# A change to a kernel

A Trainium2 kernel in raw Bass. Each change is traced through the code before it is run; then its result is given, and at the end why.

## The inputs

From the reference program:

~~~python
kernel_name = 'mk_decoder_postln_d1_seqx_r8_6158b8'
~~~

The reference program's inputs, by name, type and shape:

~~~text
x: float32 [32, 64, 128]
ctx_1024: float32 [32, 64, 128]
L0_attn_in_proj_w: float32 [384, 128]
L0_attn_in_proj_b: float32 [384]
L0_attn_out_proj_w: float32 [128, 128]
L0_attn_out_proj_b: float32 [128]
L0_xattn_Wq: float32 [128, 128]
L0_xattn_bq: float32 [128]
L0_xattn_Wk: float32 [128, 128]
L0_xattn_bk: float32 [128]
L0_xattn_Wv: float32 [128, 128]
L0_xattn_bv: float32 [128]
L0_xattn_Wo: float32 [128, 128]
L0_xattn_bo: float32 [128]
L0_ffn_sW1: float32 [1, 128, 512]
L0_ffn_sb1: float32 [1, 512]
L0_ffn_sW2: float32 [1, 512, 128]
L0_ffn_sb2: float32 [1, 128]
L0_ffn_rW1: float32 [15, 128, 256]
L0_ffn_rb1: float32 [15, 256]
L0_ffn_rW2: float32 [15, 256, 128]
L0_ffn_rb2: float32 [15, 128]
L0_ffn_gW: float32 [128, 15]
L0_ffn_gb: float32 [15]
~~~

## The kernel

This version passes the check below. Parts that the changes do not touch are left out, as marked.

~~~python
from contextlib import ExitStack
import concourse.bass as bass
from concourse import mybir
F32 = mybir.dt.float32
I32 = mybir.dt.int32
BF16 = mybir.dt.bfloat16
ALU = mybir.AluOpType
ACT = mybir.ActivationFunctionType
AX_X = mybir.AxisListType.X
P = 128
E = 128
S, B = 32, 64
T = S * B
NG = T // P
NC = 4
# ... lines 16 to 19 left out
EPS = 1e-5
# ... lines 21 to 32 left out
NE = 15
FE = 256
NX = NE + 2
TOPK = 3
EW = FE + 2 * E + 2
ROOM = T + P
NT = (TOPK * T + NE * (P - 1)) // P
TABLE = NT + -NT % 4
NL = NC + 2
RUNS = NL * NE
SOON = (NC - 1) * 4 * TOPK
NB = 8
NY = 4
# ... lines 46 to 52 left out
def build(nc, x_t, x_n, ctx_k, ctx_v, w_pack, c_pack, b_row, e_w, e_b2, g_w, g_b, k_row, out):
# ... lines 54 to 56 left out
    y_srt = nc.dram_tensor("y_srt", [NT * P, E], I32).ap()
    with ExitStack() as ctx:
        def sb(name, shape, dt=F32):
            return ctx.enter_context(nc.sbuf_tensor(name, shape, dt))
        def sem(name):
            return ctx.enter_context(nc.semaphore(name))
        psum = ctx.enter_context(nc.psum_tensor("psum", [P, 8 * 512], F32))
        bank = [psum[:, 512 * i:512 * i + 512] for i in range(8)]
# ... lines 65 to 80 left out
        probs = sb("probs", [P, 3, 512])
# ... lines 82 to 97 left out
        expert_w = sb("expert_w", [P, NX, EW])
# ... lines 99 to 104 left out
        ends = sb("ends", [P, NE], I32)
        gate_cols = sb("gate_cols", [P, NG, TOPK])
        route_in = sb("route_in", [P, 4, NE + 8])
        route_exp = sb("route_exp", [P, 4, NE + TOPK])
# ... lines 109 to 111 left out
        slot = sb("slot", [P, NG * TOPK], mybir.dt.uint32)
        totals = sb("totals", [P, NL, NE])
        more_sum = sb("more_sum", [P, NL + 1, NE])
        run_end = sb("run_end", [P, NL, NE])
# ... lines 116 to 118 left out
        t_data = sb("t_data", [P, 32], I32)
        late_f = sb("late_f", [1, LATE])
        used_f = sb("used_f", [1, NC + 1, TABLE // 2])
        done_at = sb("done_at", [1, NC + 1])
        half_most = sb("half_most", [1, 2])
        run_off = sb("run_off", [P, NL, NE])
        y_slot = sb("y_slot", [P, NG * TOPK], mybir.dt.uint32)
        t_late = sb("t_late", [1, LATE], I32)
        t_landed = sb("t_landed", [1, NC + 1, NY], I32)
# ... lines 128 to 137 left out
        mean_var3 = probs[:, 2, NG * 6:NG * 8].rearrange("p (g a) -> p g a", g=NG)
        rstd3 = probs[:, 2, NG * 8:NG * 9]
        nmean3 = probs[:, 2, NG * 9:NG * 10]
        var_eps3 = probs[:, 2, NG * 10:NG * 11]
        newton3 = probs[:, 2, NG * 11:NG * 12]
        selected = probs[:, 0, 0:4 * TOPK * NE].rearrange("p (a b) -> p a b", b=NE)
        gates = probs[:, 1, 0:NG * (NE + 1)].rearrange("p (g e) -> p g e", g=NG)
        ctx_room = expert_w[:, 0:6, 0:512]
# ... lines 146 to 153 left out
        o = NG * TOPK * P
# ... lines 155 to 158 left out
        one_hot = v_blocks_room[:, o:o + NG * TOPK * NE].rearrange("p (c n e) -> p c n e", c=NC, e=NE)
        o += NG * TOPK * NE
        mapped = v_blocks_room[:, o:o + 12 * 3 * NE].rearrange("p (n a e) -> p n a e", a=3, e=NE)
        o += 12 * 3 * NE
        moved = v_blocks_room[:, o:o + 36].rearrange("p (n a) -> p n a", a=3)
        o += 36
        y_map = v_blocks_room[:, o:o + NC * 3 * NE].rearrange("p (c a e) -> p c a e", a=3, e=NE)
# ... lines 166 to 174 left out
        x2T = ctxT_k[:, :, :, :].rearrange("p o a b -> p (o a b)")
        gatesT = ctx_kv_room[:, 3072:3072 + 2 * P].rearrange("p (a b) -> p a b", a=2)
        h_shared = [xT[:, :].rearrange("p (a b c) -> p a b c", a=2, b=2),
# ... lines 178 to 180 left out
        x_tile = k_heads_room[:, 0:NB * E].rearrange("p (a b) -> p a b", a=NB)
        o = NB * E
# ... lines 183 to 186 left out
        y_tile = k_heads_room[:, o:o + NB * E].rearrange("p (a b) -> p a b", a=NB)
# ... lines 188 to 239 left out
        s_routed = sem("s_routed")
# ... lines 241 to 250 left out
        s_landed = sem("s_landed")
        s_x_tile = [sem(f"s_x_tile{k}") for k in range(NB)]
# ... lines 253 to 257 left out
        s_tile_out = sem("s_tile_out")
        s_y_tile = sem("s_y_tile")
        s_y_stored = [sem(f"s_y_stored{k}") for k in range(NY)]
        s_y_got = [sem(f"s_y_got{c}") for c in range(NC - 1)]
# ... lines 262 to 267 stand in the diff
        s_nmean3 = sem("s_nmean3")
        s_gates = sem("s_gates")
        s_gates_turned = sem("s_gates_turned")
        s_gatesT = sem("s_gatesT")
        s_acc = sem("s_acc")
# ... lines 273 to 275 left out
        s_ln3 = sem("s_ln3")
# ... lines 277 to 315 left out
        SCALE1 = float(D) ** -0.5
        SCALE2 = float(E) ** -0.5
        CTX_EARLY = 5
        LAST_BANK = (7, 1, 2, 3)
# ... lines 320 to 326 stand in the diff
        def tile_weights(t):
            return stage[:, t % NS, :]
        def shared_bank(k, a):
            return bank[2 * (k % 2) + a]
# ... lines 331 to 334 left out
        def _(sp):
# ... lines 336 to 387 left out
            sp.dma_start(expert_w[:, :, :], e_w.rearrange("x p f -> p x f")).then_inc(s_expert_w, 16)
# ... lines 389 to 391 left out
            for e in range(0, NE, 4):
                k = min(4, NE - e)
                ends_of = nc.values_load_multi_w_load_instructions(
                    ends[0:1, e:e + k], engines=[SP], min_val=0, max_val=NE * ROOM - P,
                    skip_runtime_bounds_check_because="an expert has room for every token")[1]
                for j in range(k):
                    sp.dma_start(x_srt[bass.ds(ends_of[j], P), :], pad[:, :]).then_inc(s_filled, 16)
            late_rows = 16 * (1 + TOPK * NG - SOON)
            sp.wait_ge(s_late, 1)
            def rows_of(k):
                return sp.value_load(t_late[0:1, k:k + 1], min_val=16, max_val=late_rows)
            def x_row_of(t):
                return nc.values_load_multi_w_load_instructions(
                    tile_of(t, 0), engines=[SP], min_val=0, max_val=NE * ROOM,
                    skip_runtime_bounds_check_because="the table ends at the last tile's row")[1]
            def x_loaded(t, rows):
                if t < 4 * LATE:
                    if t % 4 == 0:
                        sp.wait_ge(s_late_rows, late_at)
# ... lines 411 to 422 stand in the diff
            sp.wait_ge(s_filled, 16 * (NE + 1))
            sp.wait_ge(s_scattered, 16 * (SOON - 1))
            for t in range(NB):
                if t == 4:
# ... lines 427 to 429 left out
            for t in range(NT):
                if t + NB < NT:
                    if t % 4 == 0:
                        if t + NB < 4 * LATE:
                            late_at = rows_of((t + NB) // 4)
# ... lines 435 to 442 stand in the diff
            sp.wait_ge(s_final_v, 1)
            store(sp, NC - 1, 3)
            sp.wait_ge(s_out, 16 * NC * PAIRS)
        @block.tensor
        def _(pe):
            pe.wait_ge(s_ones, 1)
            for _ in range(6):
                pe.matmul(bank[7][:, :], ones[:, :], ones[:, :].unsqueeze(1).broadcast_to([P, 4, P]), start=True, stop=True)
# ... lines 451 to 466 left out
            def proj_q(c):
# ... lines 468 to 470 left out
                first = P if c == 0 else 0
                pe.matmul(bank[0][:, first:512], weights[:, W_Q:W_Q + E], xT[:, 512 * c + first:512 * c + 512],
                          start=True, stop=True).then_inc(s_q_proj, 1)
            def proj_k(c):
# ... lines 475 to 477 left out
                first = P if c == 0 else 0
                pe.matmul(bank[1][:, first:512], weights[:, W_K:W_K + E], xT[:, 512 * c + first:512 * c + 512],
# ... lines 480 to 501 left out
            def subtract_max(g):
                pe.wait_ge(s_maxes, g + 1)
                pe.matmul(bank[2 + g % 2][:, :], neg_id[:, :], maxes[:, g % 2, :].unsqueeze(2).broadcast_to([P, 16, 32]),
# ... lines 505 to 589 left out
            def subtract_max2(p):
                pe.wait_ge(s_maxes2, p + 1)
                for k in range(2):
                    mm = pe.matmul(bank[2 * (p % 2) + k], neg_id[:, :], maxes2[:, p % 2, :].unsqueeze(1).unsqueeze(3).broadcast_to([P, 2, B, 4]),
# ... lines 594 to 639 left out
            def logits(c):
                bk = chain_bank(c, (s_logits_shifted, 2 * c + 1))
                for j in range(4):
                    g = 4 * c + j
                    mm = pe.matmul(bk[:, 16 * j:16 * j + NE], x2T[:, P * g:P * g + P], router_w[:, :], start=True, stop=True)
# ... lines 645 to 665 left out
            def shared_in(k):
# ... lines 667 to 671 left out
                if k >= 2:
                    pe.wait_ge(s_h_shared, 2 * (k - 1))
                for a in range(2):
                    pe.matmul(shared_bank(k, a), expert_w[:, NE + h, P * a:P * a + P], x2T[:, 512 * c:512 * c + 512],
# ... lines 676 to 684 stand in the diff
                    pe.wait_ge(s_h_shared, 4 * c + 4)
                    pe.wait_ge(s_gatesT, c // 2 + 1)
                    if c == 0:
                        pe.wait_ge(s_b2, 16)
                    if c == 1:
                        pe.wait_ge(s_acc, 1)
                    if c == 2:
                        pe.wait_ge(s_selected, NC - 1)
                    if c == NC - 1:
                        pe.wait_ge(s_ends, 2)
                        pe.wait_ge(s_landed, 1)
                    pe.matmul(bank[SHARED_BANK[c]][:, :], gatesT[:, c // 2, :], b2_blocks[:, c % 2, :], start=True, stop=False,
                              skip_group_check=True)
                o = bank[SHARED_BANK[c]][:, E * j:E * j + E]
                for k in range(2 * c, 2 * c + 2):
                    for a in range(2):
                        mm = pe.matmul(o, h_shared[c % 2][:, k % 2, a, P * j:P * j + P],
                                       expert_w[:, NE + k % 2, FE + E * a:FE + E * a + E], start=False,
                                       stop=(k % 2 == 1 and a == 1), skip_group_check=True)
                if j == 3:
                    mm.then_inc(s_shared_out, 1)
# ... lines 706 to 868 left out
            shared_out(0, 0)
            logits(3)
            shared_out(0, 1)
            shared_out(0, 2)
            ranks(3)
            shared_out(0, 3)
# ... lines 875 to 877 left out
            shared_out(1, 0)
            shared_out(1, 1)
            shared_out(1, 2)
            shared_out(1, 3)
            gates_turned(1)
            def tile_turned(t):
                pe.wait_ge(s_x_tile[t % NB], 16 * (t // NB + 1))
                if t >= 2:
                    pe.wait_ge(s_x_tileT, t - 1)
                pe.transpose(bank[t % 2][:, 0:P], x_tile[:, t % NB, :], ident).then_inc(s_tile_turned, 1)
# ... lines 888 to 896 left out
            def tile_out(t):
                pe.wait_ge(s_h_tile, t + 1)
                if t >= 2:
                    pe.wait_ge(s_y_tile, t - 1)
# ... lines 901 to 907 left out
            for i in range(NT + 2):
                if i < NT:
                    tile_turned(i)
                if 1 <= i < NT + 1:
                    tile_in(i - 1)
                if i == 2:
                    pe.wait_ge(s_acc, 2)
# ... lines 915 to 932 stand in the diff
            def q_masked(c):
                act.wait_ge(s_q_proj, c + 1)
                if c >= 2:
                    act.wait_ge(s_scores, 4 * (c - 1))
                first = 4 if c == 0 else 0
                for h in range(4):
                    a = act.activation(q_heads[:, c % 2, first:16, 32 * h:32 * h + 32],
                                       bank[0][:, :].rearrange("p (b s) -> p b s", s=S)[:, first:16, :], ACT.Identity,
# ... lines 941 to 971 left out
            def v_out(c):
                act.wait_ge(s_v_proj, c + 1)
                act.copy(v_rows[:, 4 * c:4 * c + 4, :].rearrange("p g e -> p (g e)"), bank[6 + c % 2][:, :]).then_inc(s_v_rows, 1)
            def x1T_by_octet(c):
                if c == NC - 1:
                    for j in range(4):
                        act.wait_ge(s_x1_turned, c + j + 1)
                        a = act.copy(x1T_out[:, c, :, j, :, :],
# ... lines 980 to 983 left out
                for n in range(2):
                    a = act.copy(x1T_out[:, c, n, :, :, :],
# ... lines 986 to 1024 left out
            def u2_out(p):
# ... lines 1026 to 1030 left out
                for b in range(2):
                    a = act.copy(dst[:, b, j, :, :, :],
                                 bank[6 + p % 2][:, 128 * b:128 * b + 128].rearrange("p (h j i) -> p h j i", h=2, j=16))
                a.then_inc(s_out_cols, 1)
            def x2T_out(c):
                act.wait_ge(s_x2_turned, c + 1)
                act.copy(x2T[:, 512 * c:512 * c + 512], bank[CHAIN_BANK[c]]).then_inc(s_x2T, 1)
# ... lines 1038 to 1045 left out
            def orT_out(c):
# ... lines 1047 to 1049 left out
                act.copy(o_rowsT[:, c % 2, :], bank[CHAIN_BANK[c]]).then_inc(s_o_rowsT, 1)
            def gates_out(h):
                act.wait_ge(s_gates_turned, h + 1)
                act.copy(gatesT[:, h, :], bank[7][:, P * h:P * h + P]).then_inc(s_gatesT, 1)
            def shared_gelu_late(n):
                k, a = 6 + n // 2, n % 2
# ... lines 1056 to 1062 stand in the diff
                    act.wait_ge(s_shared_psum, 2 * k + a + 1)
                    if k == 2 and a == 0:
                        act.wait_ge(s_out_rows, OCT)
                    if k >= 4 and a == 0:
                        act.wait_ge(s_shared_out, k // 2 - 1)
                    act.activation(h_shared[k // 2 % 2][:, k % 2, a, :], shared_bank(k, a), ACT.Gelu,
                                   bias=expert_w[:, NE + k % 2, EW - 2 + a:EW - 1 + a]).then_inc(s_h_shared, 1)
# ... lines 1070 to 1189 left out
            def applied3(first, count, half):
                act.wait_ge(s_nmean3, half)
                for g in range(first, first + count):
                    act.activation(acc[:, g, :], acc[:, g, :], ACT.Identity, bias=nmean3[:, g:g + 1],
                                   scale=rstd3[:, g:g + 1]).then_inc(s_final, 1)
            def root3(g0, g1, n):
                act.wait_ge(s_last_var, n)
                act.activation(rstd3[:, g0:g1], rstd3[:, g0:g1], ACT.Sqrt).then_inc(s_rstd3, 1)
            for i in range(NT + 1):
                if i < NT:
# ... lines 1200 to 1203 left out
                    for a in range(2):
                        ins = act.activation(h_tile[:, t % 2, a, :], bank[2 + t % 2][:, P * a:P * a + P], ACT.Gelu,
                                             bias=tile_weights(t)[:, EW - 2 + a:EW - 1 + a])
                    ins.then_inc(s_h_tile, 1)
                if i >= 1:
# ... lines 1209 to 1225 stand in the diff
            dve.memset(v_blocks[:, 0:B // 4, :].rearrange("p b e -> p (b e)"), 0.0).then_inc(s_v_zero, 1)
            dve.wait_ge(s_const, 16)
            dve.tensor_tensor(bias_q_masked[:, :], m_hg, bias_cols[:, 0:1].broadcast_to([P, 4]), ALU.mult)
            dve.tensor_tensor(bias_k_masked[:, :], m_h4, bias_cols[:, 1:2].broadcast_to([P, 4]), ALU.mult).then_inc(s_prep, 1)
            dve.memset(mean_var2[:, :, :, 2:3], EPS)
            dve.memset(more_sum[:, 0, :], 0.0)
# ... lines 1232 to 1234 left out
            dve.memset(run_data[:, 0, RUNS:RUNS + 1], float(NE * ROOM))
# ... lines 1236 to 1238 left out
            def k_masked_first():
                dve.wait_ge(s_prep, 2)
                dve.wait_ge(s_first_proj, 2)
                for h in range(4):
                    ins = dve.tensor_scalar(k_heads[:, 0, h, 0:P], bank[5][:, 0:P], m_h4[:, h:h + 1], bias_k_masked[:, h:h + 1],
                                            ALU.mult, ALU.add)
                ins.then_inc(s_k_start, 1)
                dve.wait_ge(s_k_proj, 1)
                for h in range(4):
                    ins = dve.tensor_scalar(k_heads[:, 0, h, P:512], bank[1][:, P:512], m_h4[:, h:h + 1],
                                            bias_k_masked[:, h:h + 1], ALU.mult, ALU.add)
                ins.then_inc(s_k_heads, 1)
            def ctx_out(i):
# ... lines 1252 to 1258 left out
                if h == 0:
                    dve.tensor_tensor(ctx_row[:, 0, :].rearrange("p (j h d) -> p j h d", j=16, h=4),
                                      bk.rearrange("p (h j d) -> p j h d", h=4, j=16),
                                      bias_rows[:, R_XK:R_XK + E].rearrange("p (j d) -> p j d", d=D).unsqueeze(2)
                                      .broadcast_to([P, 16, 4, D]), ALU.add).then_inc(s_ctx_row, 1)
                else:
                    dve.tensor_tensor(ctx_row[:, 1, :].rearrange("p (k d j) -> p k d j", k=2, d=D),
                                      bk.rearrange("p (k j d) -> p k d j", k=2, d=D),
                                      bias_rows[:, R_XV:R_XV + 2 * E].rearrange("p (j d) -> p d j", d=D).unsqueeze(1)
                                      .broadcast_to([P, 2, D, 32]), ALU.add).then_inc(s_ctx_row, 1)
# ... lines 1269 to 1315 left out
            def ln1_apply(c):
                dve.wait_ge(s_rstd1, 2 * (c + 1))
                for j in range(4):
                    dve.tensor_scalar(x1_pre[:, c % 2, j, :], x1_pre[:, c % 2, j, :], mean_var1[:, c % 2, j, 0:1],
                                      rstd1[:, c % 2, j:j + 1], ALU.subtract, ALU.mult).then_inc(s_x1, 1)
            def q_out(o):
# ... lines 1322 to 1324 left out
                dve.tensor_tensor(q_row.rearrange("p (j h d) -> p j h d", j=16, h=4),
                                  bank[4].rearrange("p (h j d) -> p j h d", h=4, j=16),
                                  bias_rows[:, R_XQ:R_XQ + E].rearrange("p (j d) -> p j d", d=D).unsqueeze(2)
                                  .broadcast_to([P, 16, 4, D]), ALU.add).then_inc(s_q_row, 1)
# ... lines 1329 to 1336 left out
            def q_masked_first(ms):
                dve.wait_ge(s_q_turned, 1)
                for h in range(2, 4):
                    ins = dve.tensor_scalar(q_heads2[:, 0, 64 * ms.start:64 * ms.stop, h].rearrange("p (m t) -> p m t", t=B),
                                            qT[:, 0, :].rearrange("p (t m) -> p m t", m=8)[:, ms, :], m_h4[:, h:h + 1],
                                            None, ALU.mult)
# ... lines 1343 to 1360 left out
            def head_sum(p):
# ... lines 1362 to 1367 left out
                elif p >= NORM_V + 2:
                    dve.wait_ge(s_probs2_v, p - 1 - NORM_V)
                dve.reciprocal(inv_sums2[:, p % 2, :], prob_sums2[:, p % 2, :]).then_inc(s_inv_sums2, 1)
            def normalise2_v(p):
                dve.wait_ge(s_inv_sums2, 2 * (p + 1))
                dve.tensor_tensor(probs2[:, p % 3, :].rearrange("p (t h) -> p t h", t=B),
                                  probs2[:, p % 3, :].rearrange("p (t h) -> p t h", t=B),
                                  inv_sums2[:, p % 2, :].unsqueeze(2).broadcast_to([P, B, 16]), ALU.mult).then_inc(s_probs2_v, 1)
# ... lines 1376 to 1392 left out
            def ln2_mean(c):
                dve.wait_ge(s_rstd2, c + 1)
                dve.scalar_tensor_tensor(out=nmean2[:, c % 2, :], in0=mean_var2[:, c % 2, :, 0], scalar=-1.0,
                                         in1=rstd2[:, c % 2, :], op0=ALU.mult, op1=ALU.mult).then_inc(s_nmean2, 1)
            step = [0]
            def routed(ins):
                step[0] += 1
                ins.then_inc(s_routed, 1)
                dve.wait_ge(s_routed, step[0])
            def route_top(c):
# ... lines 1403 to 1406 left out
                dve.tensor_tensor(route_in[:, :, 0:NE], bank[CHAIN_BANK[c]][:, 0:64].rearrange("p (g e) -> p g e", e=16)[:, :, 0:NE],
                                  router_b[:, :].unsqueeze(1).broadcast_to([P, 4, NE]), ALU.add).then_inc(s_logits_shifted, 1)
# ... lines 1409 to 1415 left out
                o4 = one_hot[:, c, :, :].rearrange("p (g k) e -> p g k e", k=TOPK)
                routed(dve.tensor_tensor(o4, row_consts[:, K_IOTA:K_IOTA + NE].unsqueeze(1).unsqueeze(1).broadcast_to([P, 4, TOPK, NE]),
                                         top_experts[:, :, 0:TOPK].unsqueeze(3).broadcast_to([P, 4, TOPK, NE]), ALU.is_equal))
# ... lines 1419 to 1423 left out
                dve.tensor_tensor(route_exp[:, :, :], route_in[:, :, 0:NE + TOPK],
                                  route_in[:, :, NE:NE + 1].broadcast_to([P, 4, NE + TOPK]), ALU.subtract).then_inc(s_logits_shifted, 1)
            def route_slots(c):
                dve.wait_ge(s_ranks, c + 1)
                dve.tensor_tensor(selected[:, :, :].rearrange("p (g k) e -> p g k e", k=TOPK), one_hot[:, c, :, :].rearrange("p (g k) e -> p g k e", k=TOPK),
                                  bank[CHAIN_BANK[c]][:, 0:64].rearrange("p (g e) -> p g e", e=16)[:, :, 0:NE]
                                  .unsqueeze(2).broadcast_to([P, 4, TOPK, NE]), ALU.mult).then_inc(s_selected, 1)
# ... lines 1431 to 1433 left out
            def route_gates(c):
# ... lines 1435 to 1441 left out
                dve.tensor_tensor(gates[:, 4 * c:4 * c + 4, 0:NE], route_in[:, :, 0:NE], chosen[:, 4 * c:4 * c + 4, :],
                                  ALU.mult).then_inc(s_gates, 1)
            def router_ready():
# ... lines 1445 to 1447 left out
                dve.tensor_scalar(carry[:, 0, :], row_consts[:, K_BASE:K_BASE + NE], 1.0 / P, None, ALU.mult).then_inc(s_router_ready, 1)
                dve.wait_ge(s_router_ready, 4)
            def shared_result(c):
                dve.wait_ge(s_shared_out, c + 1)
                dve.scalar_tensor_tensor(out=acc[:, 4 * c:4 * c + 4, :],
                                         in0=x2[:, 4 * c:4 * c + 4, :], scalar=2.0,
                                         in1=bank[SHARED_BANK[c]].rearrange("p (g e) -> p g e", e=E),
                                         op0=ALU.mult, op1=ALU.add).then_inc(s_acc, 1)
# ... lines 1456 to 1605 left out
            dve.tensor_tensor(totals[:, 2:NL, :], so_far, row_consts[:, K_BASE:K_BASE + NE].unsqueeze(1).broadcast_to([P, NC, NE]),
                              ALU.subtract).then_inc(s_ends, 1)
            shared_result(0)
# ... lines 1609 to 1611 left out
            by_expert = table_room.rearrange("p (c e j) -> p c e j", c=NL, j=NE)
            flat = totals[:, 2:NL, :].rearrange("p c e -> p (c e)")
            routed(dve.tensor_tensor(by_level, flat.unsqueeze(2).broadcast_to([P, NC * NE, NJ]),
                                     row_consts[:, K_J + 1:K_J + 1 + NJ].unsqueeze(1).broadcast_to([P, NC * NE, NJ]), ALU.is_gt))
            routed(dve.tensor_reduce(flat, by_level, AX_X, ALU.add))
            routed(dve.tensor_scalar(flat, flat, 1.0, None, ALU.add))
            for c in range(NL):
                ins = dve.tensor_tensor(by_expert[:, c, :, :], totals[:, c, :].unsqueeze(1).broadcast_to([P, NE, NE]),
                                        row_consts[:, K_L:K_FIRST].rearrange("p (e j) -> p e j", j=NE), ALU.mult)
            routed(ins)
            routed(dve.tensor_reduce(more_sum[:, 1:NL + 1, :], by_expert, AX_X, ALU.add))
            dve.tensor_scalar(late_f[:, :], row_consts[0:1, K_T + 3:K_T + 4 * LATE:4], more_sum[0:1, 1, NE - 1:NE],
                              float(16 * (TOPK * NG - SOON)), ALU.is_ge, ALU.mult)
            routed(dve.tensor_tensor(run_end[:, :, :], more_sum[:, 1:NL + 1, :], more_sum[:, 0:NL, :], ALU.subtract))
            dve.tensor_scalar(t_late[:, :], late_f[:, :], 16.0, None, ALU.add).then_inc(s_late, 1)
            routed(dve.tensor_tensor(run_end[:, :, :], run_end[:, :, :],
                                     more_sum[:, 0:NL, NE - 1:NE].broadcast_to([P, NL, NE]), ALU.add))
            dve.tensor_scalar(run_over[:, 1:RUNS + 1], run_end[:, :, :].rearrange("p c e -> p (c e)"), place, None, ALU.is_le)
            routed(dve.tensor_tensor(run_off[:, :, :], totals[:, :, :], run_end[:, :, :], ALU.subtract))
            routed(dve.scalar_tensor_tensor(out=run_data[:, 0, 0:RUNS].rearrange("p (c e) -> p c e", c=NL), in0=run_off[:, :, :],
                                            scalar=float(P), in1=row_consts[:, K_BASE:K_BASE + NE].unsqueeze(1)
                                            .broadcast_to([P, NL, NE]), op0=ALU.mult, op1=ALU.add))
            routed(dve.tensor_tensor(run_over[:, 0:RUNS + 1], run_over[:, 0:RUNS + 1], run_over[:, 1:RUNS + 2], ALU.subtract))
            run_here = table_room[:, 0:2 * RUNS + 2].rearrange("p (a r) -> p a r", a=2)
            routed(dve.tensor_tensor(run_here, run_data[:, :, :],
                                     run_over[:, 0:RUNS + 1].unsqueeze(1).broadcast_to([P, 2, RUNS + 1]), ALU.mult))
            routed(dve.tensor_reduce(tile_data[:, 0:2], run_here, AX_X, ALU.add))
            routed(dve.scalar_tensor_tensor(out=tile_data[:, 0:1], in0=place, scalar=float(P), in1=tile_data[:, 0:1],
                                            op0=ALU.mult, op1=ALU.add))
            routed(dve.tensor_scalar(tile_data[:, 0:1], tile_data[:, 0:1], float(NE * ROOM), None, ALU.min))
# ... lines 1642 to 1645 left out
            def expert_staged(t, expert_of):
                if t % 4 == 0:
                    expert_of = nc.values_load_multi_w_load_instructions(
                        tile_of(t, 1), engines=[mybir.EngineType.DVE], min_val=0, max_val=NE,
# ... lines 1650 to 1652 left out
                dve.tensor_copy(stage[:, t % NS, :],
                                expert_w[:, bass.ds(expert_of[t % 4], 1), :].rearrange("p a b -> p (a b)")).then_inc(s_staged, 1)
                return expert_of
            def xinT_out(t):
                dve.wait_ge(s_tile_turned, t + 1)
                if t >= 2:
                    dve.wait_ge(s_tile_psum, t - 1)
                dve.tensor_copy(x_tileT[:, t % 2, :], bank[t % 2][:, 0:P]).then_inc(s_x_tileT, 1)
# ... lines 1661 to 1675 stand in the diff
                elif n == 5:
                    routed(dve.tensor_scalar(used_f[:, :, :], used_f[:, :, :], 16.0, None, ALU.mult))
                elif n == 6:
                    with nc.allow_low_precision(reason="whole numbers below 2**24"):
                        dve.tensor_reduce(t_landed[0:1, :, :], used_f[:, :, :].rearrange("p c (j k) -> p c k j", k=NY),
                                          AX_X, ALU.add).then_inc(s_landed, 1)
            at = run_data[:, 0, 0:RUNS].rearrange("p (c e) -> p c e", c=NL)
            def y_map_first():
                dve.tensor_copy(y_map[:, 0, 2, :], row_consts[:, K_FIRST:K_FIRST + NE])
                routed(dve.tensor_tensor(y_map[:, 0, 0, :], at[:, 0, :], at[:, 1, :], ALU.subtract))
                routed(dve.tensor_tensor(y_map[:, 0, 0, :], y_map[:, 0, 0, :], totals[:, 0, :], ALU.mult))
                routed(dve.tensor_tensor(y_map[:, 0, 0, :], y_map[:, 0, 0, :], at[:, 1, :], ALU.add))
            def y_map_turns():
                dve.scalar_tensor_tensor(out=y_map[:, 1:NC, 2, :], in0=totals[:, 2:NL - 1, :], scalar=float(P),
                                         in1=row_consts[:, K_BASE:K_BASE + NE].unsqueeze(1).broadcast_to([P, NC - 1, NE]),
                                         op0=ALU.mult, op1=ALU.add)
                routed(dve.tensor_tensor(grew[:, 0:NC - 1, :], totals[:, 2:NL - 1, :], totals[:, 1:NL - 2, :], ALU.is_gt))
            def y_map_step(c):
                routed(dve.tensor_tensor(y_map[:, c, 1, :], at[:, c + 2, :], y_map[:, c, 0, :], ALU.subtract))
            def y_map_next(c):
                routed(dve.tensor_tensor(grew[:, c, :], grew[:, c, :], y_map[:, c, 1, :], ALU.mult))
# ... lines 1697 to 1708 stand in the diff
                elif n == 6:
                    routed(dve.tensor_tensor(moved[:, :, 0], moved[:, :, 0], moved[:, :, 1], ALU.add))
                elif n == 7:
                    dve.tensor_tensor(y_slot[:, cols], slot[:, cols], moved[:, :, 0], ALU.subtract).then_inc(s_y_slots, 1)
            def added(c, k):
                if k == 0:
                    dve.wait_ge(s_y_got[c], 16 * 4 * TOPK)
                    dve.wait_ge(s_acc, c + 1)
# ... lines 1717 to 1719 left out
                for g in range(4 * c, 4 * c + 4):
                    ins = dve.scalar_tensor_tensor(out=acc[:, g, :], in0=routed_y[k][:, g, :], scalar=gate_cols[:, g, k:k + 1],
                                                   in1=acc[:, g, :], op0=ALU.mult, op1=ALU.add)
                ins.then_inc(s_y_sum, 1)
            def last_added(g, k):
                routed(dve.scalar_tensor_tensor(out=acc[:, g, :], in0=routed_y[k][:, g, :], scalar=gate_cols[:, g, k:k + 1],
                                                in1=acc[:, g, :], op0=ALU.mult, op1=ALU.add))
            def last_stats(g):
                routed(dve.bn_stats(bn3[:, g, :], acc[:, g, :]))
                routed(dve.bn_aggr(mean_var3[:, g, :], bn3[:, g, :]))
            def last_root(g0, g1, n):
                gs = slice(g0, g1)
                routed(dve.tensor_scalar(var_eps3[:, gs], mean_var3[:, gs, 1], EPS, None, ALU.add))
                dve.reciprocal(rstd3[:, gs], var_eps3[:, gs]).then_inc(s_last_var, 1)
                dve.wait_ge(s_rstd3, n)
                newton_step(gs)
                dve.scalar_tensor_tensor(out=nmean3[:, gs], in0=mean_var3[:, gs, 0], scalar=-1.0,
                                         in1=rstd3[:, gs], op0=ALU.mult, op1=ALU.mult).then_inc(s_nmean3, 1)
            def sum_stats(c):
                dve.wait_ge(s_y_sum, 4 * c + TOPK)
# ... lines 1740 to 1742 left out
                dve.wait_ge(s_y_sum, 4 * c + TOPK + 1)
                for j in range(4):
                    ins = dve.bn_aggr(mean_var3[:, 4 * c + j, :], bn3[:, 4 * c + j, :])
                ins.then_inc(s_ln3, 1)
                dve.wait_ge(s_ln3, 2 * c + 1)
                dve.tensor_scalar(var_eps3[:, 4 * c:4 * c + 4], mean_var3[:, 4 * c:4 * c + 4, 1], EPS, None, ALU.add).then_inc(s_ln3, 1)
            def root_seed(c0, c1):
                gs = slice(4 * c0, 4 * c1)
                dve.wait_ge(s_ln3, 2 * c1)
                routed(dve.tensor_scalar(rstd3[:, gs].bitcast(I32), var_eps3[:, gs].bitcast(I32), 1, None, ALU.logical_shift_right))
                routed(dve.tensor_scalar(rstd3[:, gs].bitcast(I32), rstd3[:, gs].bitcast(I32), -1.0, float(0x5f3759df),
                                         ALU.mult, ALU.add))
            def newton_step(gs):
                routed(dve.scalar_tensor_tensor(out=newton3[:, gs], in0=var_eps3[:, gs], scalar=-0.5, in1=rstd3[:, gs],
                                                op0=ALU.mult, op1=ALU.mult))
                routed(dve.tensor_tensor(newton3[:, gs], newton3[:, gs], rstd3[:, gs], ALU.mult))
                routed(dve.scalar_tensor_tensor(out=rstd3[:, gs], in0=newton3[:, gs], scalar=1.5, in1=rstd3[:, gs],
                                                op0=ALU.add, op1=ALU.mult))
            def root_newton(c0, c1):
                newton_step(slice(4 * c0, 4 * c1))
            def sum_mean(c0, c1):
                gs = slice(4 * c0, 4 * c1)
                dve.scalar_tensor_tensor(out=nmean3[:, gs], in0=mean_var3[:, gs, 0], scalar=-1.0,
                                         in1=rstd3[:, gs], op0=ALU.mult, op1=ALU.mult).then_inc(s_nmean3, 1)
            def sum_applied(first, count, root):
                dve.wait_ge(s_nmean3, root)
                for g in range(first, first + count):
                    dve.tensor_scalar(acc[:, g, :], acc[:, g, :], rstd3[:, g:g + 1], nmean3[:, g:g + 1],
                                      ALU.mult, ALU.add).then_inc(s_final_v, 1)
            for t in range(NS):
                expert_of = expert_staged(t, expert_of)
            tiles_landed(0)
            y_map_first()
            shared_result(1)
# ... lines 1777 to 1788 stand in the diff
                if t in (11, 13, 15):
# ... lines 1790 to 1795 stand in the diff
                    if t == SUMS_AT[c] + 3:
                        sum_stats(c)
                if NS <= t + 2 < NT:
                    expert_of = expert_staged(t + 2, expert_of)
            root_seed(0, NC - 2)
# ... lines 1801 to 1827 stand in the diff
        @block.gpsimd
        def _(pool):
            pool.memset(v_blocks[:, B // 4:B, :].rearrange("p b e -> p (b e)"), 0.0).then_inc(s_v_zero, 1)
            pool.memset(minus_half[:, :], -0.5)
            def x_biased(c):
# ... lines 1833 to 1835 left out
                pool.tensor_tensor(x_rows[:, 4 * c:4 * c + 4, :], x_rows[:, 4 * c:4 * c + 4, :],
                                   bias_rows[:, R_BO:R_BO + E].unsqueeze(1).broadcast_to([P, 4, E]), ALU.add).then_inc(s_x_biased, 1)
            def normalise(g):
                pool.wait_ge(s_inv_sums, 2 * (g + 1))
                pool.tensor_tensor(probs[:, g % 3, :].rearrange("p (a t) -> p a t", t=S),
                                   probs[:, g % 3, :].rearrange("p (a t) -> p a t", t=S),
                                   inv_sums[:, g % 2, :].unsqueeze(2).broadcast_to([P, 16, S]), ALU.mult).then_inc(s_probs, 1)
            def rsqrt1(c):
                pool.wait_ge(s_ln1, 3 * (c + 1))
                pool.tensor_scalar(rstd1[:, c % 2, :], mean_var1[:, c % 2, :, 1], EPS, None, ALU.add).then_inc(s_rstd1, 1)
                pool.wait_ge(s_rstd1, 2 * (c + 1) - 1)
                pool.tensor_tensor(rstd1[:, c % 2, :], rstd1[:, c % 2, :], minus_half[:, :], ALU.pow).then_inc(s_rstd1, 1)
            def normalise2(p):
                pool.wait_ge(s_inv_sums2, 2 * (p + 1))
                pool.tensor_tensor(probs2[:, p % 3, :].rearrange("p (t h) -> p t h", t=B),
                                   probs2[:, p % 3, :].rearrange("p (t h) -> p t h", t=B),
                                   inv_sums2[:, p % 2, :].unsqueeze(2).broadcast_to([P, B, 16]), ALU.mult).then_inc(s_probs2, 1)
            def x1_biased(c):
                pool.wait_ge(s_x1_loaded[c], 32)
                pool.tensor_tensor(x1[:, 4 * c:4 * c + 4, :], x1[:, 4 * c:4 * c + 4, :],
                                   bias_rows[:, R_XO:R_XO + E].unsqueeze(1).broadcast_to([P, 4, E]), ALU.add).then_inc(s_x1_biased, 1)
# ... lines 1857 to 1859 left out
            def scatter(first, count):
                for n in range(first, first + count):
                    g, k = n // TOPK, n % TOPK
# ... lines 1863 to 1916 left out
            normalise2(13)
            scatter(8, 4)
            scatter(12, 3)
            rsqrt2(2)
# ... lines 1921 to 1929 stand in the diff
                if n < 4 * TOPK * (NC - 1):
                    got = s_y_got[g // 4]
                else:
                    got = s_y_last[g % 4] if g < NG - 1 else s_y_end[k]
                pool.indirect_dma_start(out=routed_y[k][:, g, :].bitcast(I32), out_offset=None, in_=y_srt,
                                        in_offset=bass.IndirectOffsetOnAxis(ap=y_slot[:, n:n + 1], axis=0)).then_inc(got, 16)
            def tiles_through(counts):
# ... lines 1937 to 1942 stand in the diff
            for n in range(2 * TOPK):
                gathered(n)
            tiles_through(first)
            for n in range(2 * TOPK, 4 * TOPK):
                gathered(n)
            for c in range(1, NC):
# ... lines 1949 to 1951 left out
                for n in range(4 * TOPK * c, 4 * TOPK * (c + 1)):
                    gathered(n)
            pool.wait_ge(s_scattered, 16 * (SOON - 1))
            pool.wait_ge(s_late_rows, 16 * (1 + TOPK * NG - SOON))
def layout(inputs):
# ... lines 1957 to 1995 left out
    a["k_row"] = np.concatenate([e, ROOM * e, t, P * t, P * np.arange(T // P),
                                 (e[None, :] <= e[:, None]).ravel(), ROOM * e + P, np.tile(e, NL), [NE]]).astype(np.float32)
# ... lines 1998 to 2010 left out
~~~

## The check

Each version is built for the chip and then run in the instruction-level simulator with its race detector on. The run must end, and the outputs must be finite and agree with the reference within bounds. A version can fail by a data race, a semaphore race, a deadlock, NaN or inf, wrong values, a read of memory that it has not written, or a refusal by the build. The simulator fills memory that was never written with NaN and refuses most reads of bytes that still belong to an earlier tile.

## Change 1, to the kernel above

~~~diff
--- before.py
+++ after.py
@@ -262,6 +262,8 @@
         s_y_sum = sem("s_y_sum")
         s_y_through = sem("s_y_through")
         s_y_slots = sem("s_y_slots")
+        s_y_map = sem("s_y_map")
+        s_y_moved = sem("s_y_moved")
         s_y_last = [sem(f"s_y_last{j}") for j in range(3)]
         s_y_end = [sem(f"s_y_end{k}") for k in range(TOPK)]
         s_last_var = sem("s_last_var")
@@ -320,7 +322,10 @@
         NORM_V = 14
         CHAIN_BANK = (5, 4, 5, 4)
         SUMS_AT = (47, 57)
-        Y_SLOTS_AT = (1, 16, 25, 34)
+        Y_SLOTS_AT = (8, 16, 25, 34)
+        SHARED_OUT_TILES = (46, 47, 48, 49)
+        SHARED_IN_TILES = (52, 53, 55, 56)
+        SHARED_TILES = (60, 61, 62, 63)
         SHARED_BANK = (6, 6, 5, 4)
         def tile_of(m, what):
             return t_data[m // 32 * 32 + what:m // 32 * 32 + what + 1, m % 32:m % 32 + 4]
@@ -411,12 +416,14 @@
                 elif t == 4 * LATE:
                     sp.wait_ge(s_late_rows, late_rows)
                 sp.dma_start(x_tile[:, t % NB, :], x_srt[bass.ds(rows[t % 4], P), :]).then_inc(s_x_tile[t % NB], 16)
-            def y_stored(p):
-                sp.wait_ge(s_y_tile, 2 * p + 2)
-                if p >= NY:
-                    sp.wait_ge(s_y_stored[p % NY], 16 * (p // NY))
-                sp.dma_start(y_srt[2 * P * p:2 * P * p + 2 * P, :].rearrange("(a p) e -> p a e", p=P),
-                             y_tile[:, 2 * p % NB:2 * p % NB + 2, :].bitcast(I32)).then_inc(s_y_stored[p % NY], 16)
+            def y_stored(n):
+                first, last = max(2 * n - 1, 0), min(2 * n, NT - 1)
+                sp.wait_ge(s_y_tile, last + 1)
+                if n >= NY:
+                    sp.wait_ge(s_y_stored[n % NY], 16 * (n // NY))
+                room = (first + 1) % NB
+                sp.dma_start(y_srt[P * first:P * last + P, :].rearrange("(a p) e -> p a e", p=P),
+                             y_tile[:, room:room + last + 1 - first, :].bitcast(I32)).then_inc(s_y_stored[n % NY], 16)
             late_at = rows_of(0)
             sp.wait_ge(s_tables, 1)
             x_rows_at = x_row_of(0)
@@ -435,8 +442,8 @@
                         x_rows_at = x_row_of(t + NB)
                     sp.wait_ge(s_tile_turned, t + 1)
                     x_loaded(t + NB, x_rows_at)
-                if t % 2 == 1:
-                    y_stored(t // 2)
+                if t % 2 == 0 or t == NT - 1:
+                    y_stored((t + 1) // 2)
             for g in range(NG - 1):
                 sp.wait_ge(s_final, g + 1)
                 store(sp, g // 4, g % 4)
@@ -676,9 +683,12 @@
                               start=True, stop=True).then_inc(s_shared_psum, 1)
             def shared_in_late(n):
                 k, a = 6 + n // 2, n % 2
+                if n == 0:
+                    pe.wait_ge(s_acc, NC - 1)
+                    pe.wait_ge(s_landed, 1)
                 if n >= 2:
                     pe.wait_ge(s_h_shared, 4 * (NC - 1) + n - 1)
-                pe.matmul(bank[a], expert_w[:, NE + k % 2, P * a:P * a + P], x2T[:, 512 * (NC - 1):512 * NC],
+                pe.matmul(bank[4 + a], expert_w[:, NE + k % 2, P * a:P * a + P], x2T[:, 512 * (NC - 1):512 * NC],
                           start=True, stop=True).then_inc(s_shared_psum, 1)
             def shared_out(c, j):
                 if j == 0:
@@ -915,18 +925,12 @@
                     pe.wait_ge(s_gatesT, 2)
                 if i >= 2:
                     tile_out(i - 2)
-            shared_in_late(0)
-            shared_in_late(1)
-            shared_out(2, 0)
-            shared_out(2, 1)
-            shared_out(2, 2)
-            shared_out(2, 3)
-            shared_in_late(2)
-            shared_in_late(3)
-            shared_out(3, 0)
-            shared_out(3, 1)
-            shared_out(3, 2)
-            shared_out(3, 3)
+                if i in SHARED_OUT_TILES:
+                    shared_out(2, SHARED_OUT_TILES.index(i))
+                if i in SHARED_IN_TILES:
+                    shared_in_late(SHARED_IN_TILES.index(i))
+                if i in SHARED_TILES:
+                    shared_out(3, SHARED_TILES.index(i))
         @block.scalar
         def _(act):
             act.dma_start(consts[:, :], c_pack).then_inc(s_const, 16)
@@ -1056,7 +1060,7 @@
                 act.wait_ge(s_shared_psum, 4 * (NC - 1) + n + 1)
                 if n == 0:
                     act.wait_ge(s_shared_out, NC - 2)
-                act.activation(h_shared[(NC - 1) % 2][:, k % 2, a, :], bank[a], ACT.Gelu,
+                act.activation(h_shared[(NC - 1) % 2][:, k % 2, a, :], bank[4 + a], ACT.Gelu,
                                bias=expert_w[:, NE + k % 2, EW - 2 + a:EW - 1 + a]).then_inc(s_h_shared, 1)
             def shared_gelu(k):
                 for a in range(2):
@@ -1209,17 +1213,16 @@
                     t = i - 1
                     act.wait_ge(s_tile_out, t + 1)
                     if t >= NB:
-                        act.wait_ge(s_y_stored[t // 2 % NY], 16 * (t // 2 // NY))
-                    act.copy(y_tile[:, t % NB, :], bank[6 + t % 2][:, 0:E]).then_inc(s_y_tile, 1)
-            shared_gelu_late(0)
-            shared_gelu_late(1)
-            shared_gelu_late(2)
-            shared_gelu_late(3)
+                        act.wait_ge(s_y_stored[(t + 1) // 2 % NY], 16 * ((t + 1) // 2 // NY))
+                    act.copy(y_tile[:, (t + 1) % NB, :], bank[6 + t % 2][:, 0:E]).then_inc(s_y_tile, 1)
+                if i - 1 in SHARED_IN_TILES:
+                    shared_gelu_late(SHARED_IN_TILES.index(i - 1))
             applied3(0, 4 * (NC - 2), 1)
+            root3(4 * (NC - 2), 4 * (NC - 1), 1)
             applied3(4 * (NC - 2), 4, 2)
-            root3(NG - 4, NG - 1, 1)
+            root3(NG - 4, NG - 1, 2)
             applied3(NG - 4, 3, 3)
-            root3(NG - 1, NG, 2)
+            root3(NG - 1, NG, 3)
         @block.vector
         def _(dve):
             dve.memset(ones[:, :], 1.0).then_inc(s_ones, 1)
@@ -1661,15 +1664,15 @@
             expert_of = None
             def tiles_landed(n):
                 if n == 0:
-                    dve.tensor_copy(done_at[:, 1:NC + 1], more_sum[0:1, NL + 1 - NC:NL + 1, NE - 1])
+                    dve.tensor_scalar(done_at[:, 1:NC + 1], more_sum[0:1, NL + 1 - NC:NL + 1, NE - 1], 1.0, None, ALU.add)
                     routed(dve.tensor_reduce(half_most[:, 0:1], count_bank[0:1, 64 + NC * NE:64 + (NC + 1) * NE], AX_X, ALU.max))
                 elif n == 1:
-                    routed(dve.tensor_scalar(half_most[:, 1:2], done_at[:, 1:2], float(-NE), None, ALU.add))
+                    routed(dve.tensor_scalar(half_most[:, 1:2], done_at[:, 1:2], float(-NE - 1), None, ALU.add))
                 elif n == 2:
                     routed(dve.scalar_tensor_tensor(out=half_most[:, 0:1], in0=half_most[:, 0:1], scalar=float(P),
                                                     in1=half_most[:, 1:2], op0=ALU.is_gt, op1=ALU.mult))
                 elif n == 3:
-                    routed(dve.tensor_scalar(done_at[:, 0:1], half_most[:, 0:1], float(NE), None, ALU.add))
+                    routed(dve.tensor_scalar(done_at[:, 0:1], half_most[:, 0:1], float(NE + 1), None, ALU.add))
                 elif n == 4:
                     routed(dve.tensor_tensor(used_f[:, :, :], row_consts[0:1, K_T:K_T + TABLE:2].unsqueeze(1).broadcast_to([1, NC + 1, TABLE // 2]),
                                              done_at[:, :].unsqueeze(2).broadcast_to([1, NC + 1, TABLE // 2]), ALU.is_lt))
@@ -1697,12 +1700,14 @@
                 routed(dve.tensor_tensor(y_map[:, c + 1, 0, :], y_map[:, c, 0, :], grew[:, c, :], ALU.add))
             def y_slots(c, n):
                 cols = slice(12 * c, 12 * c + 12)
-                if n == 0:
+                if n == 0 and c > 0:
                     routed(dve.tensor_tensor(mapped, one_hot[:, c, :, :].unsqueeze(2).broadcast_to([P, 12, 3, NE]),
                                              y_map[:, c, :, :].unsqueeze(1).broadcast_to([P, 12, 3, NE]), ALU.mult))
-                elif n == 2:
+                elif n == 2 and c > 0:
                     routed(dve.tensor_reduce(moved, mapped, AX_X, ALU.add))
                 elif n == 4:
+                    if c == 0:
+                        dve.wait_ge(s_y_moved, 7)
                     routed(dve.tensor_tensor(moved[:, :, 2], slot[:, cols], moved[:, :, 2], ALU.is_ge))
                 elif n == 5:
                     routed(dve.tensor_tensor(moved[:, :, 1], moved[:, :, 1], moved[:, :, 2], ALU.mult))
@@ -1777,12 +1782,13 @@
             for t in range(NT):
                 xinT_out(t)
                 if t == 0:
-                    y_map_step(0)
+                    dve.tensor_tensor(y_map[:, 0, 1, :], at[:, 2, :], y_map[:, 0, 0, :], ALU.subtract).then_inc(s_y_map, 1)
                 if t == 2:
                     tiles_landed(1)
                 if 4 <= t < 9:
                     tiles_landed(t - 2)
                 if t == 9:
+                    dve.wait_ge(s_y_map, 1)
                     y_map_turns()
                 if t in (10, 12, 14):
                     y_map_next((t - 10) // 2)
@@ -1790,6 +1796,8 @@
                     y_map_step((t - 9) // 2)
                 for c in range(NC):
                     y_slots(c, t - Y_SLOTS_AT[c])
+                if t == 51:
+                    shared_result(2)
                 for c in range(NC - 2):
                     if t - SUMS_AT[c] in (0, 1, 2):
                         added(c, t - SUMS_AT[c])
@@ -1801,27 +1809,23 @@
             for n in range(3):
                 root_newton(0, NC - 2)
             sum_mean(0, NC - 2)
-            shared_result(2)
             for k in range(TOPK):
                 added(NC - 2, k)
             sum_stats(NC - 2)
             shared_result(NC - 1)
-            root_seed(NC - 2, NC - 1)
-            for n in range(3):
-                root_newton(NC - 2, NC - 1)
-            sum_mean(NC - 2, NC - 1)
+            last_root(4 * (NC - 2), 4 * (NC - 1), 1)
             dve.wait_ge(s_acc, NC)
             for j in range(3):
                 dve.wait_ge(s_y_last[j], 16 * TOPK)
                 for k in range(TOPK):
                     last_added(NG - 4 + j, k)
                 last_stats(NG - 4 + j)
-            last_root(NG - 4, NG - 1, 1)
+            last_root(NG - 4, NG - 1, 2)
             for k in range(TOPK):
                 dve.wait_ge(s_y_end[k], 16)
                 last_added(NG - 1, k)
             last_stats(NG - 1)
-            last_root(NG - 1, NG, 2)
+            last_root(NG - 1, NG, 3)
             dve.wait_ge(s_nmean3, 4)
             dve.tensor_scalar(acc[:, NG - 1, :], acc[:, NG - 1, :], rstd3[:, NG - 1:NG], nmean3[:, NG - 1:NG],
                               ALU.mult, ALU.add).then_inc(s_final_v, 1)
@@ -1921,9 +1925,22 @@
             scatter(15, 3)
             rsqrt2(3)
             scatter(18, 30)
-            pool.wait_ge(s_landed, 1)
+            def y_slots_first():
+                pool.wait_ge(s_y_map, 1)
+                pool.tensor_tensor(mapped, one_hot[:, 0, :, :].unsqueeze(2).broadcast_to([P, 12, 3, NE]),
+                                   y_map[:, 0, :, :].unsqueeze(1).broadcast_to([P, 12, 3, NE]), ALU.mult).then_inc(s_y_moved, 1)
+                pool.wait_ge(s_y_moved, 1)
+                pool.tensor_tensor(mapped[:, :, :, 0:7], mapped[:, :, :, 0:7], mapped[:, :, :, 7:14], ALU.add).then_inc(s_y_moved, 1)
+                pool.wait_ge(s_y_moved, 2)
+                pool.tensor_tensor(mapped[:, :, :, 0:3], mapped[:, :, :, 0:3], mapped[:, :, :, 3:6], ALU.add).then_inc(s_y_moved, 1)
+                pool.tensor_tensor(mapped[:, :, :, 6], mapped[:, :, :, 6], mapped[:, :, :, 14], ALU.add).then_inc(s_y_moved, 1)
+                pool.wait_ge(s_y_moved, 4)
+                pool.tensor_tensor(mapped[:, :, :, 0], mapped[:, :, :, 0], mapped[:, :, :, 1], ALU.add).then_inc(s_y_moved, 1)
+                pool.tensor_tensor(mapped[:, :, :, 6], mapped[:, :, :, 6], mapped[:, :, :, 2], ALU.add).then_inc(s_y_moved, 1)
+                pool.wait_ge(s_y_moved, 6)
+                pool.tensor_tensor(moved, mapped[:, :, :, 0], mapped[:, :, :, 6], ALU.add).then_inc(s_y_moved, 1)
             def landed(i):
-                return [pool.value_load(t_landed[0:1, i, k:k + 1], min_val=16 * ((max(NE, 4 * TOPK * i) + 1) // 2 // NY),
+                return [pool.value_load(t_landed[0:1, i, k:k + 1], min_val=16 * ((max(NE, 4 * TOPK * i) // 2 + 1) // NY),
                                         max_val=16 * (TABLE // 2 // NY)) for k in range(NY)]
             def gathered(n):
                 g, k = n // TOPK, n % TOPK
@@ -1937,6 +1954,8 @@
                 for k in range(NY):
                     pool.wait_ge(s_y_stored[k], counts[k])
                 pool.sem_inc(s_y_through, 1)
+            y_slots_first()
+            pool.wait_ge(s_landed, 1)
             half, first = landed(0), landed(1)
             tiles_through(half)
             pool.wait_ge(s_y_slots, 1)
~~~

### Trace

1. Hunks in order.
- New semaphores `s_y_map`, `s_y_moved`.
- `Y_SLOTS_AT[0]` goes from 1 to 8; three tuples of tile indices.
- `y_stored(n)`: tiles 2n-1..2n, `y_tile` slot `(first+1) % NB`, `s_y_stored[n % 4]`.
- SP loop: stores at even t and at NT-1.
- `shared_in_late`: banks 4, 5 for 0, 1; waits on `s_acc` 3 and `s_landed` 1.
- PE: `shared_out(2)`, `shared_in_late`, `shared_out(3)` move into the tile loop.
- `shared_gelu_late` reads `bank[4 + a]`.
- ACT: `y_tile` slot `(t+1) % NB`; late gelus in the loop; a third `root3`.
- `tiles_landed`: `done_at` grows by 1.
- `y_slots`: c = 0 steps 0 and 2 leave DVE.
- DVE loop: `s_y_map` increment and wait; `shared_result(2)` at t = 51.
- DVE tail: `last_root` for chunk 2, counts 1, 2, 3.
- Pool: `y_slots_first` on `mapped`, `moved`; new `min_val`; `s_landed` wait moved.

2. Numbers. T = 2048, NG = 16, NT = (6144 + 1905) // 128 = 62, TABLE = 64. The PE loop runs i = 0..63, so i = 60..63 all occur; ACT runs i = 0..62, covering i-1 = 52, 53, 55, 56.

3. Stores. n = 0: tile 0, room 1, one slot; ACT writes slot 1. n = 1: tiles 1, 2, room 2, slots 2, 3. n = 4: tiles 7, 8, room 0, slots 0, 1. n = 30: tiles 59, 60, room 4, slots 4, 5. n = 31 (t = 61): tile 61, room 6, ACT slot 62 % 8 = 6. Room is even for n ≥ 1, so a pair never passes slot 7. There are 32 stores, 8 per semaphore, 128 at most, equal to `max_val` 16·(32//4). Is a slot rewritten before its store ends? Tile 8 reuses slot 1 of store 0 and waits `s_y_stored[0]` ≥ 16. Tile 9 reuses slot 2 of store 1: 5 % 4 = 1, value 16. Tile 7 first writes slot 0. Tile 61 waits `s_y_stored[3]` ≥ 112, store 27, tiles 53, 54. `if n >= NY` keeps one DMA in flight per semaphore.

4. SP order. At t, SP has waited `s_tile_turned` t+1, then waits `s_y_tile` t+1, which needs `tile_out(t)` at PE i = t+2, hence x tile t+2, issued at SP trip t-6. No cycle forms.

5. Landed counts. With D tiles done, `done_at` = D+1 and `used_f` marks j with 2j < D+1. The last tile D-1 sits in store D // 2. D odd: j < (D+1)/2 includes (D-1)/2 = D // 2. D even: the last tile D-1 needs store D/2, and 2·(D/2) = D < D+1 holds. D = 62 gives j up to 31, the last store issued. `half_most[1]` = D+1-16 = D-15 as before; `done_at[0]` is 16 or D+1. For D = 15, j = 0..7, two per semaphore, 32; `min_val` = 16·((7+1)//4) = 32. For i = 4, D ≥ 48: 25 stores, least 6 each, 96 = 16·(25//4). They agree.

6. `y_slots_first`. Operands are `mapped`, `moved`, `one_hot`, `y_map`, all SBUF, fp32 views of at most four dims, legal for GpSimd, which lacks PSUM. Sum: columns 0..6 take 7..13; 0..2 take 3..5; 6 takes 14; 0 takes 1; 6 takes 2; `moved` = 0 + 6. All 15 columns enter once. Pairs without a wait between them touch columns {0..5} and {6, 14}, then {0, 1} and {6, 2}: disjoint. Waits 1, 2, 4, 6 each equal the full count issued. Who writes the inputs? `y_map[:, 0, 1]` carries the `s_y_map` increment; `y_map[:, 0, 0]` and `[:, 0, 2]` precede it in `y_map_first`, ending in `routed`, and `one_hot` is routed earlier. DVE waits `s_y_moved` 7 at t = 12 before reading `moved`, and rewrites `mapped` only at t = 16. `y_map_next(0)` at t = 10 reads `y_map[:, 0, 1]` after the t = 9 wait and writes `y_map[:, 1, 0]`, which Pool does not read.

7. Does t = 12 stall for ever? Pool needs only `s_y_map` (t = 0) and the issue of `scatter(18, 30)`; the waits in `scatter` are left out. The old Pool `s_landed` wait is retained after the block.

8. `shared_out(2)` at i = 46, bank 5. Waits: `s_h_shared` 12, `s_gatesT` 2, `s_selected` 3, the last being the chunk-2 read of `CHAIN_BANK[2]` = 5. The tile loop uses banks 0, 1 (turn), 2, 3 (gelu), 6, 7 (out); bank 5 is free of it as printed, `tile_in` being left out. Interleaved `start=True` matmuls clear bits only in their own bank, by the Trainium skill, "PSUM — Partial Sum Buffer", so the group in bank 5 survives. Where `shared_gelu(4)`, `(5)` stand is left out.

9. `shared_result(2)` at t = 51 waits `s_shared_out` 3, posted at i = 49. PE i = 52 turns tile 52, then waits `s_acc` 3. DVE reaches t = 51 needing `s_tile_turned` 52 and `s_tile_psum` 50, both earlier. `s_acc` order stays 1, 2, 3, 4 from one engine.

10. Late matmuls. n = 0 writes bank 4, n = 1 bank 5 after `s_acc` 3 shows the read of bank 5 complete. Bank 4 previously opened behind `s_ends` 2 and `s_landed` 1; `s_landed` is posted at t = 8, after the `s_ends` write in DVE's routed chain. n = 2 waits `s_h_shared` 13 (gelu 0, ACT i = 53, needing `tile_out(52)` at PE i = 54); n = 3 waits 14. PE i = 55 follows 54, so no cycle. `shared_out(3, 0)` waits 16 before writing bank 4: gelu 2 has read it. The gelus write `h_shared[1]` behind `s_shared_out` 2, which covers its reader `shared_out(1)`; `shared_out(2)` reads `h_shared[0]`. Gelu stays within one function with the tile gelus.

11. Are banks 0, 1 losing a guard? The late matmuls have left them, so nothing remains to order there.

12. Tail. `last_root(8, 12, 1)` reads `mean_var3[:, 8:12, 1]`, written by `bn_aggr` and waited through `s_ln3` 5 in `sum_stats(2)`. It rewrites `var_eps3[:, 8:12]`, last written by the `s_ln3` 6 instruction; the removed `root_seed` carried that wait. This is a write after a write of the same value on VectorE's in-order queue, with `shared_result(3)` in between, and the following read is behind `routed`. A detector strict on same-engine write-after-write could flag it; the Trainium skill's warning concerns read-after-write. ACT: `applied3` at `s_nmean3` 1, `root3` at `s_last_var` 1, and so on to 3; `s_rstd3` 1, 2, 3 and `s_nmean3` 1..4 match. `s_final` totals 15.

13. Weighing. No certain fault appears. Possible ones, in order: the unguarded rewrite of `var_eps3[:, 8:12]`; the late matmul into bank 4, closed by `pe.wait_ge(s_landed, 1)`; Pool's use of `mapped`, closed by `dve.wait_ge(s_y_moved, 7)`. The riskiest new access is the matmul into bank 5, closed by `pe.wait_ge(s_acc, NC - 1)`. The forecast is a pass, with a data race the likeliest alternative.

Verdict before the run: it passes the check (chance of passing: 64 in 100).

### Result

The version failed with a data race.

~~~text
RaceCondition: Single-core race (core 0)
WRITE(probs) without proper synchronization with prior op WRITE(probs) which is DVE instruction #629, but this WRITE is only synchronized with DVE instructions through #628.
Prior Instruction I-5587 : DVE TensorScalarPtr wait:S[s_ln3]>=5 out=[dt.float32@probs_set+1192:[[1536, 128], [1, 4]]] in=[dt.float32@probs_set+1137:[[1536, 128], [2, 4]], 0.00001] op0=AluOpType.add reverse0=False op1=AluOpType.bypass reverse1=False apply_transpose=False is_tensor_scalar_addr=False is_scalar_tensor_tensor=False is_tensor_tensor_scan=False negate_second_output=False  update:S[s_ln3]++1
Current Instruction I-5590 : DVE TensorScalarPtr out=[dt.float32@probs_set+1192:[[1536, 128], [1, 4]]] in=[dt.float32@probs_set+1137:[[1536, 128], [2, 4]], 0.00001] op0=AluOpType.add reverse0=False op1=AluOpType.bypass reverse1=False apply_transpose=False is_tensor_scalar_addr=False is_scalar_tensor_tensor=False is_tensor_tensor_scan=False negate_second_output=False  update:S[s_routed]++1
~~~

## Why change 1 failed

Another version passed the same check. Against the failing version:

~~~diff
--- before.py
+++ after.py
@@ -1734,7 +1734,10 @@
                 routed(dve.bn_aggr(mean_var3[:, g, :], bn3[:, g, :]))
             def last_root(g0, g1, n):
                 gs = slice(g0, g1)
-                routed(dve.tensor_scalar(var_eps3[:, gs], mean_var3[:, gs, 1], EPS, None, ALU.add))
+                if n == 1:
+                    dve.wait_ge(s_ln3, 2 * (NC - 1))
+                else:
+                    routed(dve.tensor_scalar(var_eps3[:, gs], mean_var3[:, gs, 1], EPS, None, ALU.add))
                 dve.reciprocal(rstd3[:, gs], var_eps3[:, gs]).then_inc(s_last_var, 1)
                 dve.wait_ge(s_rstd3, n)
                 newton_step(gs)
~~~

The message names two VectorE writes of the same four columns of `probs`. `var_eps3` starts at 2·512 + 16·10 = 1184, so offset 1192 is `var_eps3[:, 8:12]`. I-5587 is the last line of `sum_stats(NC - 2)`: it waits for `s_ln3` 5, writes, and raises the count to 6. I-5590 is the first line of `last_root(4 * (NC - 2), 4 * (NC - 1), 1)`, which writes those columns again. Only `shared_result(NC - 1)` stands between them, and it waits on `s_shared_out`. VectorE is thus synchronized through #628, not #629. The deciding rule comes from the message: on VectorE a write after a write of the same bytes needs a wait that covers the earlier write, or an explicit drain. In the passing kernel chunk 2 had one writer, and its reader `root_seed` opened with `dve.wait_ge(s_ln3, 2 * c1)`, value 6; the change removed that call. The repair drops the second write for `n == 1` and waits `s_ln3` ≥ 2·(NC − 1) = 6 before `reciprocal`. That is a cure: one writer, and its readers ordered behind it. Only the checker likely objects (not run on a chip): both instructions carry identical operands and write the same value, and the reader followed `routed`.

The trace in hindsight. Step 12 found the pair and the lost wait: "the removed `root_seed` carried that wait". It then set the fault aside as "a write after a write of the same value on VectorE's in-order queue", granting only that a strict detector "could flag it". Step 13 repeated this with "No certain fault appears", although the gap exists on every schedule. It ranked this rewrite first among the possible faults, yet wrongly called the matmul into bank 5 "the riskiest new access" and forecast a pass. The printed code showed it: the last `s_ln3` wait before the second write is `2 * c + 1` = 5, the first write posts 6, and neither `shared_result` nor `last_root` waits for 6. The Trainium skill, "VectorE: DVE Perf Modes", measures read after write only, so it could not close a write after write; step 12 closed on the absence of a rule. The counts in steps 2 to 5 hold on recount. The other two suspects of step 13 stand unchanged in the passing version.

To carry over. When one helper replaces another (`last_root` for `root_seed`), list what the new one writes and which waits the old one held. A second write of the same columns on VectorE, with no wait that covers the first write and no explicit drain between them, is a race for this checker even when the values are equal.
